# Redistribution of the previous group's sampling tiles over the phases of the current group, with its picture-load schedule

A Trainium2 kernel in raw Bass, reviewed for correctness before it was run.

## The reference

~~~python
import numpy as np
import jax
import jax.numpy as jnp
def _softmax(x, axis=-1):
    return jax.nn.softmax(x, axis=axis)
def _gelu(x):
    return jax.nn.gelu(x, approximate=True)
def _silu(x):
    return jax.nn.silu(x)
def _sigmoid(x):
    return jax.nn.sigmoid(x)
def _layernorm(x, axis=-1, eps=1e-05):
    m = jnp.mean(x, axis=axis, keepdims=True)
    v = jnp.var(x, axis=axis, keepdims=True)
    return (x - m) / jnp.sqrt(v + eps)
def _scatter_add(tgt, idx, src, axis=0):
    return tgt.at[idx].add(src)
def _segment_sum(src, seg, n):
    return jax.ops.segment_sum(src, seg, n)
kernel_name = 'mk_conv_preact_d4_conv_nchw64_r2_d1e8b8'
def setup_inputs(seed: int=0):
    np.random.seed(seed)
    _w = jnp.asarray
    def _rec_inputs():
        import jax
        import jax.numpy as jnp
        _gk = jax.random.key(seed)
        x = 7.22e-05 + 1 * jax.random.normal(jax.random.fold_in(_gk, 1), (32, 32, 32, 32), jnp.float32)
        return x
    x = _rec_inputs()
    def _L0_conv_setup():
        import jax, jax.numpy as jnp
        import numpy as np
        PS = 8
        E = 8
        def patchify(x, ps):
            B, C, h, w = x.shape
            nv, nh = (h // ps, w // ps)
            xp = jnp.pad(x, ((0, 0), (0, 0), (1, 1), (1, 1)))
            k = ps + 2
            iv = jnp.arange(nv)[:, None] * ps + jnp.arange(k)[None, :]
            ih = jnp.arange(nh)[:, None] * ps + jnp.arange(k)[None, :]
            win = xp[:, :, iv[:, None, :, None], ih[None, :, None, :]]
            return win.reshape(B * nv * nh, C, k, k)
        def unpatchify(y, h, w, ps):
            y = y[:, :, 1:-1, 1:-1]
            nv, nh = (h // ps, w // ps)
            C = y.shape[1]
            p = y.reshape(-1, C, nv * nh, ps * ps)
            B = p.shape[0]
            p = p.transpose(0, 1, 3, 2)
            p = p.reshape(B, C, ps, ps, nv, nh)
            p = p.transpose(0, 1, 4, 2, 5, 3)
            return p.reshape(B, C, h, w)
        key = jax.random.key(seed)
        k1, k2, k3 = jax.random.split(key, 3)
        C = 32
        x = jax.random.normal(k1, (32, C, 32, 32), dtype=jnp.float32)
        Wg = jax.random.normal(k2, (C, E), dtype=jnp.float32) * 0.05
        bg = jnp.zeros((E,), dtype=jnp.float32)
        Wexp = jax.random.normal(k3, (E, C, C, 3, 3), dtype=jnp.float32) * 0.05
        bexp = jnp.zeros((E, C), dtype=jnp.float32)
        return {'x': x, 'Wg': Wg, 'bg': bg, 'Wexp': Wexp, 'bexp': bexp}
    _L0_conv_all = _L0_conv_setup()
    _L0_conv_in = {k: v for k, v in _L0_conv_all.items() if k in ('Wg', 'bg', 'Wexp', 'bexp')}
    del _L0_conv_all
    def _L1_conv_setup():
        import jax, jax.numpy as jnp
        import numpy as np
        B, C_IN, H, W = (32, 32, 64, 64)
        C_OUT, E, K = (32, 4, 3)
        key = jax.random.key(seed)
        k1, k2, k3, k4 = jax.random.split(key, 4)
        x = jax.random.normal(k1, (B, C_IN, H, W), dtype=jnp.float32)
        w_route = jax.random.normal(k2, (E, C_IN), dtype=jnp.float32) * (1.0 / np.sqrt(C_IN))
        b_route = jax.random.normal(k3, (E,), dtype=jnp.float32) * 0.01
        fan_in = C_IN * K * K
        w_experts = jax.random.normal(k4, (E, C_OUT, C_IN, K, K), dtype=jnp.float32) * (1.0 / np.sqrt(fan_in))
        return {'x': x, 'w_route': w_route, 'b_route': b_route, 'w_experts': w_experts}
    _L1_conv_all = _L1_conv_setup()
    _L1_conv_in = {k: v for k, v in _L1_conv_all.items() if k in ('w_route', 'b_route', 'w_experts')}
    del _L1_conv_all
    def _L2_conv_setup():
        import jax, jax.numpy as jnp
        import numpy as np
        NUM_EMBEDDINGS = 512
        EMBEDDING_DIM = 32
        COMMITMENT_COST = 0.25
        key = jax.random.key(seed)
        k1, k2 = jax.random.split(key)
        B, D, H, W = (32, EMBEDDING_DIM, 32, 32)
        inputs = jax.random.normal(k1, (B, D, H, W), dtype=jnp.float32)
        lim = 1.0 / NUM_EMBEDDINGS
        codebook = jax.random.uniform(k2, (NUM_EMBEDDINGS, EMBEDDING_DIM), dtype=jnp.float32, minval=-lim, maxval=lim)
        return {'inputs': inputs, 'codebook': codebook}
    _L2_conv_all = _L2_conv_setup()
    _L2_conv_in = {k: v for k, v in _L2_conv_all.items() if k in ('codebook',)}
    del _L2_conv_all
    def _L3_conv_setup():
        import jax, jax.numpy as jnp
        import numpy as np
        K = 3
        def _bilinear_sample_one(img, px, py):
            C, H, W = img.shape
            x0 = jnp.floor(px)
            y0 = jnp.floor(py)
            x1 = x0 + 1.0
            y1 = y0 + 1.0
            wx1 = px - x0
            wx0 = 1.0 - wx1
            wy1 = py - y0
            wy0 = 1.0 - wy1
            def tap(xi, yi, w):
                valid = (xi >= 0) & (xi <= W - 1) & (yi >= 0) & (yi <= H - 1)
                xc = jnp.clip(xi, 0, W - 1).astype(jnp.int32)
                yc = jnp.clip(yi, 0, H - 1).astype(jnp.int32)
                v = img[:, yc, xc]
                return v * (w * valid)[None]
            return tap(x0, y0, wx0 * wy0) + tap(x1, y0, wx1 * wy0) + tap(x0, y1, wx0 * wy1) + tap(x1, y1, wx1 * wy1)
        key = jax.random.key(seed)
        k1, k2, k3 = jax.random.split(key, 3)
        N, C_in, C_out, H, W = (8, 32, 32, 64, 64)
        inputs = jax.random.normal(k1, (N, C_in, H, W), dtype=jnp.float32)
        w_grid = jax.random.normal(k2, (2 * K * K, C_in), dtype=jnp.float32) * 0.01
        b_grid = jnp.zeros((2 * K * K,), dtype=jnp.float32)
        w_conv = jax.random.normal(k3, (C_out, C_in, K, K), dtype=jnp.float32) / np.sqrt(C_in * K * K)
        return {'inputs': inputs, 'w_grid': w_grid, 'b_grid': b_grid, 'w_conv': w_conv}
    _L3_conv_all = _L3_conv_setup()
    _L3_conv_in = {k: v for k, v in _L3_conv_all.items() if k in ('w_grid', 'b_grid', 'w_conv')}
    del _L3_conv_all
    return {'x': x, 'L0_conv_Wg': _L0_conv_in['Wg'], 'L0_conv_bg': _L0_conv_in['bg'], 'L0_conv_Wexp': _L0_conv_in['Wexp'], 'L0_conv_bexp': _L0_conv_in['bexp'], 'L1_conv_w_route': _L1_conv_in['w_route'], 'L1_conv_b_route': _L1_conv_in['b_route'], 'L1_conv_w_experts': _L1_conv_in['w_experts'], 'L2_conv_codebook': _L2_conv_in['codebook'], 'L3_conv_w_grid': _L3_conv_in['w_grid'], 'L3_conv_b_grid': _L3_conv_in['b_grid'], 'L3_conv_w_conv': _L3_conv_in['w_conv']}
def reference(x, L0_conv_Wg, L0_conv_bg, L0_conv_Wexp, L0_conv_bexp, L1_conv_w_route, L1_conv_b_route, L1_conv_w_experts, L2_conv_codebook, L3_conv_w_grid, L3_conv_b_grid, L3_conv_w_conv):
    import jax
    import jax.numpy as jnp
    def _L0_conv_ref(x, Wg, bg, Wexp, bexp):
        import jax, jax.numpy as jnp
        import numpy as np
        PS = 8
        E = 8
        def patchify(x, ps):
            B, C, h, w = x.shape
            nv, nh = (h // ps, w // ps)
            xp = jnp.pad(x, ((0, 0), (0, 0), (1, 1), (1, 1)))
            k = ps + 2
            iv = jnp.arange(nv)[:, None] * ps + jnp.arange(k)[None, :]
            ih = jnp.arange(nh)[:, None] * ps + jnp.arange(k)[None, :]
            win = xp[:, :, iv[:, None, :, None], ih[None, :, None, :]]
            return win.reshape(B * nv * nh, C, k, k)
        def unpatchify(y, h, w, ps):
            y = y[:, :, 1:-1, 1:-1]
            nv, nh = (h // ps, w // ps)
            C = y.shape[1]
            p = y.reshape(-1, C, nv * nh, ps * ps)
            B = p.shape[0]
            p = p.transpose(0, 1, 3, 2)
            p = p.reshape(B, C, ps, ps, nv, nh)
            p = p.transpose(0, 1, 4, 2, 5, 3)
            return p.reshape(B, C, h, w)
        B, C, H, W = x.shape
        v_pad = PS - H % PS
        h_pad = PS - W % PS
        x = jnp.pad(x, ((0, 0), (0, 0), (0, v_pad), (0, h_pad)))
        h, w = (x.shape[2], x.shape[3])
        patched = patchify(x, PS)
        feat = patched.mean(axis=(2, 3))
        logits = feat @ Wg + bg
        probs = jax.nn.softmax(logits, axis=-1)
        routing = jax.nn.one_hot(jnp.argmax(logits, axis=-1), E, dtype=probs.dtype) * probs
        def expert(w_, b_):
            y = jax.lax.conv_general_dilated(patched, w_, (1, 1), 'SAME', dimension_numbers=('NCHW', 'OIHW', 'NCHW'))
            return jax.nn.relu(y + b_[None, :, None, None])
        outs = jax.vmap(expert)(Wexp, bexp)
        combined = jnp.einsum('ne,encij->ncij', routing, outs)
        y = unpatchify(combined, h, w, PS)
        return y[:, :, :H, :W]
    def _L1_conv_ref(x, w_route, b_route, w_experts):
        import jax, jax.numpy as jnp
        import numpy as np
        B, C_IN, H, W = (32, 32, 64, 64)
        C_OUT, E, K = (32, 4, 3)
        pooled = jnp.mean(x, axis=(2, 3))
        routing = jax.nn.sigmoid(pooled @ w_route.T + b_route)
        w_mixed = jnp.einsum('be,eoihw->boihw', routing, w_experts)
        def conv_one(xi, wi):
            return jax.lax.conv_general_dilated(xi[None], wi, window_strides=(1, 1), padding='SAME', dimension_numbers=('NCHW', 'OIHW', 'NCHW'))[0]
        y = jax.vmap(conv_one)(x, w_mixed)
        return y
    def _L2_conv_ref(inputs, codebook):
        import jax, jax.numpy as jnp
        import numpy as np
        NUM_EMBEDDINGS = 512
        EMBEDDING_DIM = 32
        COMMITMENT_COST = 0.25
        x = jnp.transpose(inputs, (0, 2, 3, 1))
        input_shape = x.shape
        flat = x.reshape(-1, EMBEDDING_DIM)
        distances = jnp.sum(flat * flat, axis=1, keepdims=True) + jnp.sum(codebook * codebook, axis=1) - 2.0 * flat @ codebook.T
        indices = jnp.argmin(distances, axis=1)
        quantized = codebook[indices].reshape(input_shape)
        quantized = x + jax.lax.stop_gradient(quantized - x)
        return jnp.transpose(quantized, (0, 3, 1, 2))
    def _L3_conv_ref(inputs, w_grid, b_grid, w_conv):
        import jax, jax.numpy as jnp
        import numpy as np
        K = 3
        def _bilinear_sample_one(img, px, py):
            C, H, W = img.shape
            x0 = jnp.floor(px)
            y0 = jnp.floor(py)
            x1 = x0 + 1.0
            y1 = y0 + 1.0
            wx1 = px - x0
            wx0 = 1.0 - wx1
            wy1 = py - y0
            wy0 = 1.0 - wy1
            def tap(xi, yi, w):
                valid = (xi >= 0) & (xi <= W - 1) & (yi >= 0) & (yi <= H - 1)
                xc = jnp.clip(xi, 0, W - 1).astype(jnp.int32)
                yc = jnp.clip(yi, 0, H - 1).astype(jnp.int32)
                v = img[:, yc, xc]
                return v * (w * valid)[None]
            return tap(x0, y0, wx0 * wy0) + tap(x1, y0, wx1 * wy0) + tap(x0, y1, wx0 * wy1) + tap(x1, y1, wx1 * wy1)
        N, C, H, W = inputs.shape
        k = K
        off = jnp.einsum('nchw,oc->nohw', inputs, w_grid) + b_grid[None, :, None, None]
        off = off.transpose(0, 2, 3, 1).reshape(N, H, W, k, k, 2)
        base_x = jnp.linspace(-1.0, 1.0, W)
        base_y = jnp.linspace(-1.0, 1.0, H)
        koff_x = jnp.linspace(-(k - 1) / (W - 1), (k - 1) / (W - 1), k)
        koff_y = jnp.linspace(-(k - 1) / (H - 1), (k - 1) / (H - 1), k)
        gx = base_x[None, None, :, None, None] + koff_x[None, None, None, None, :] + off[..., 0]
        gy = base_y[None, :, None, None, None] + koff_y[None, None, None, :, None] + off[..., 1]
        gx = gx.transpose(0, 1, 3, 2, 4).reshape(N, H * k, W * k)
        gy = gy.transpose(0, 1, 3, 2, 4).reshape(N, H * k, W * k)
        px = (gx + 1.0) * 0.5 * (W - 1)
        py = (gy + 1.0) * 0.5 * (H - 1)
        sampled = jax.vmap(_bilinear_sample_one)(inputs, px, py)
        out = jax.lax.conv_general_dilated(sampled, w_conv, window_strides=(k, k), padding='VALID', dimension_numbers=('NCHW', 'OIHW', 'NCHW'))
        return out
    def _gn(v, G=32, eps=1e-05):
        B_, C_, H_, W_ = v.shape
        g = v.reshape(B_, G, C_ // G, H_, W_)
        m = jnp.mean(g, axis=(2, 3, 4), keepdims=True)
        s = jnp.var(g, axis=(2, 3, 4), keepdims=True)
        return ((g - m) / jnp.sqrt(s + eps)).reshape(v.shape)
    def _ln_c(v, eps=1e-06):
        m = jnp.mean(v, axis=1, keepdims=True)
        s = jnp.var(v, axis=1, keepdims=True)
        return (v - m) / jnp.sqrt(s + eps)
    def _ln_t(v, eps=1e-05):
        m = jnp.mean(v, axis=-1, keepdims=True)
        s = jnp.var(v, axis=-1, keepdims=True)
        return (v - m) / jnp.sqrt(s + eps)
    def _to_tokens(v):
        B_, C_, H_, W_ = v.shape
        return v.reshape(B_, C_, H_ * W_).transpose(0, 2, 1)
    def _from_tokens(t, like):
        B_, C_, H_, W_ = like.shape
        return t.transpose(0, 2, 1).reshape(B_, C_, H_, W_)
    x = x + _L0_conv_ref(_gn(x), L0_conv_Wg, L0_conv_bg, L0_conv_Wexp, L0_conv_bexp)
    x = x + _L1_conv_ref(_gn(x), L1_conv_w_route, L1_conv_b_route, L1_conv_w_experts)
    x = x + _L2_conv_ref(_gn(x), L2_conv_codebook)
    x = x + _L3_conv_ref(_gn(x), L3_conv_w_grid, L3_conv_b_grid, L3_conv_w_conv)
    return x
_drawn_inputs = setup_inputs
def setup_inputs(seed=0):
    import zlib
    import numpy as np
    out = dict(_drawn_inputs(seed))
    spreads = {'L0_conv_bg': (0.0, 0.1), 'L0_conv_bexp': (0.0, 0.644), 'L3_conv_b_grid': (0.0, 0.1)}
    factors = {'L1_conv_w_route': 64.0, 'L1_conv_b_route': 8.0, 'L2_conv_codebook': 57.51}
    for name, (base, spread) in spreads.items():
        noise = np.random.default_rng([zlib.crc32(name.encode()), seed]).standard_normal(out[name].shape)
        drawn = base * np.exp(spread * noise) if base else spread * noise
        out[name] = jnp.asarray(drawn.astype(out[name].dtype))
    for name, factor in factors.items():
        out[name] = (out[name] * factor).astype(out[name].dtype)
    return out
~~~

## The kernel before

This version passed the check below.

Parts that the change does not touch are left out, as marked.

~~~python
from contextlib import ExitStack
import numpy as np
import concourse.bass as bass
from concourse import mybir
ALU = mybir.AluOpType
ACT = mybir.ActivationFunctionType
AX = mybir.AxisListType
F32 = mybir.dt.float32
U32 = mybir.dt.uint32
BF16 = mybir.dt.bfloat16
F16 = mybir.dt.float16
B, C, H, W = 32, 32, 32, 32
PIX = H * W
IMG = 4
GROUPS = B // IMG
P = IMG * C
PS = 8
NV = H // PS + 1
PATCHES = NV * NV
WIN = PS + 2
G0 = NV * PS + 2
WROW = WIN * WIN
CUT = PS * WIN
E0 = 8
HALF = 4
ROWN = NV * PS * PS
E1 = 4
G1 = W + 2
TAPS = 9
DENSE = 3
GT = TAPS - DENSE
BLK = 4
NBLK = W // BLK
XB = 4
KC = NBLK // XB
XW = BLK + 1
UNIT = 4
ZR = NBLK * DENSE
CODES = 512
CCH = CODES // 128
TILES = PIX // 128
CORN = 4
CHUNKS = -(-(W + 1) * G1 // 128)
TROWS = CHUNKS * 128
XP3 = TROWS + G1 + 2
ROW = GT * CORN * C
TC = TAPS * C
EPS = 1e-5
RING = 8
GROUP_TILES = 32
WHOLE = float(3 << 22)
FAR = 100.0
PARTS = 3
INPUTS = ["x", "Wg", "bg", "Wexp", "bexp", "w_route", "b_route", "w_mix", "codebook", "codebook_t",
          "w_grid", "b_grid", "w_conv", "ident", "pick_expert", "sum_experts", "same_image",
          "code_iota", "first_rank", "grid", "row_at", "column_at", "block_at"]
def build(nc, A):
    ctx = ExitStack()
    with ctx:
        def sb(name, shape, dt=F32):
            return ctx.enter_context(nc.sbuf_tensor(name, shape, dt))
        def bank(name):
            return ctx.enter_context(nc.psum_tensor(name, [128, 512], F32))
        def sem(name):
            return ctx.enter_context(nc.semaphore(name))
# ... lines 66 to 111 left out
        mx = sb("mx", [PATCHES, 3, IMG])
        rt_t = sb("rt_t", [IMG * E0, PATCHES])
        rtb = sb("rtb", [128, 2 * IMG, PATCHES])
        ex0 = sb("ex0", [128, IMG, 2, ROWN])
        blocks = sb("blocks", [128, 2 * NV * ROWN])
        win = blocks[:, 0:PATCHES * WROW].rearrange("p (n s) -> p n s", s=WROW)
        yc = blocks[:, 0:NV * ROWN]
        yb = blocks[:, NV * ROWN:2 * NV * ROWN]
        xp1 = sb("xp1", [128, G1 * G1])
        sm1 = sb("sm1", [128, 4, E1])
        mix = sb("mix", [128, TC])
        bd1 = sb("bd1", [128, TAPS, 128])
        xn2 = sb("xn2", [128, PIX])
        xs2 = sb("xs2", [128, IMG, 128])
        onehot = sb("onehot", [128, 2, CODES], BF16)
        onehot_t = sb("onehot_t", [128, 2, CODES], BF16)
        ident_b = sb("ident_b", [128, 128], BF16)
        top = sb("top", [128, 2, 8])
        code = sb("code", [128, 2, 8], U32)
        q2 = sb("q2", [128, PIX])
        xp3 = sb("xp3", [128, XP3])
        pos = sb("pos", [128, 2, IMG, TILES * TAPS])
        cell = sb("cell", [128, 2, IMG, TILES * TAPS])
        over = sb("over", [128, 2, IMG, TILES * TAPS])
        idx = sb("idx_sb", [128, 2, IMG, TILES, TAPS], U32)
        wq = sb("wq", [128, 2, IMG, TILES, GT * CORN])
        blk = sb("blk", [128, 2, IMG, TILES, DENSE])
        near = sb("near", [128, 2, IMG, TILES, DENSE, XW])
        tent = sb("tent", [128, 2, KC, DENSE, 128 * UNIT])
        picture = sb("picture", [128, 2, KC, XW * C])
        strip = sb("strip", [128, DENSE, XW, C])
        ring = sb("ring", [128, RING, ROW])
        pair = sb("pair", [128, GT, 2, C])
        samp = sb("samp", [128, 2, TC])
        samp_t = sb("samp_t", [128, 3, 128])
        fin = sb("fin", [128, PIX])
        P0, P1, P2, P3, P4, P5, PT, PO = [bank(f"bank{n}") for n in range(8)]
        PP = [P0, P1, P2, P3, P4]
        SCORES = [P0, P1, P3]
        CELLS = [P2, P3, P4]
        win_dram = nc.dram_tensor("windows", [IMG, C * PATCHES, WROW], F32).ap()
        sum_dram = nc.dram_tensor("window_means", [IMG, C * PATCHES], F32).ap()
        y_dram = nc.dram_tensor("y_patches", [IMG, C * PATCHES, PS * PS], F32).ap()
        table = [[nc.dram_tensor(f"cells_{h}_{i}", [TROWS, CORN * C], F32).ap() for i in range(IMG)] for h in range(2)]
        flat_dram = [[nc.dram_tensor(f"flat_{h}_{i}", [TROWS, C], F32).ap() for i in range(IMG)] for h in range(2)]
        z_dram = [[nc.dram_tensor(f"z_rows_{h}_{i}", [TILES // UNIT, ZR, 128 * UNIT], F32).ap() for i in range(IMG)]
                  for h in range(2)]
        loaded = sem("loaded")
        loaded_later = sem("loaded_later")
        zeroed = sem("zeroed")
        sq_ready = sem("sq_ready")
        norms_ready = sem("norms_ready")
        x_loaded = sem("x_loaded")
        x3_ready = sem("x3_ready")
        var_ready = sem("var_ready")
        sd_ready = sem("sd_ready")
        win_ready = sem("win_ready")
        win_out = [sem(f"win_out{i}") for i in range(IMG)]
        xs0_loaded = sem("xs0_loaded")
        wsum_ready = sem("wsum_ready")
        wsum_out = sem("wsum_out")
        feat_loaded = sem("feat_loaded")
        feat_turned = sem("feat_turned")
        feat_sb = sem("feat_sb")
        logit_ready = sem("logit_ready")
        diff_ready = sem("diff_ready")
        exp_ready = sem("exp_ready")
        route_ready = sem("route_ready")
        route_t = sem("route_t")
        route_t_sb = sem("route_t_sb")
        route_b = sem("route_b")
        conv0_done = sem("conv0_done")
        relu_done = sem("relu_done")
        gated = sem("gated")
        sum0_done = sem("sum0_done")
        yc_done = sem("yc_done")
        y_out = [sem(f"y_out{i}") for i in range(IMG)]
        y_in = sem("y_in")
        pooled = sem("pooled")
        rlog_ready = sem("rlog_ready")
        z_ready = sem("z_ready")
        ez_ready = sem("ez_ready")
        bd_ready = sem("bd_ready")
        conv1_done = sem("conv1_done")
        x2_ready = sem("x2_ready")
        xn2_ready = sem("xn2_ready")
        staged2 = sem("staged2")
        score_done = sem("score_done")
        onehot_ready = sem("onehot_ready")
        turned = sem("turned")
        turned_sb = sem("turned_sb")
        q_done = sem("q_done")
        qx_ready = sem("qx_ready")
        qx_turned = sem("qx_turned")
        xn3_ready = sem("xn3_ready")
        flat3_ready = sem("flat3_ready")
        off_done = sem("off_done")
        cells_t = sem("cells_t")
        cells_sb = sem("cells_sb")
        tabled = [sem(f"tabled{i}") for i in range(IMG)]
        idx_ready = sem("idx_ready")
        flat_out = [sem(f"flat_out{i}") for i in range(IMG)]
        rows_ready = sem("rows_ready")
        rows_turned = sem("rows_turned")
        rows_sb = sem("rows_sb")
        rows_out = [sem(f"rows_out{i}") for i in range(IMG)]
        tent_loaded = [sem(f"tent_loaded{u}") for u in range(2)]
        picture_loaded = [sem(f"picture_loaded{u}") for u in range(2)]
        tent_ready = sem("tent_ready")
        strip_done = sem("strip_done")
        consumed = sem("consumed")
        gathered = [sem(f"gathered{t}") for t in range(RING)]
        samp_ready = sem("samp_ready")
        samp_turned = sem("samp_turned")
        samp_sb = sem("samp_sb")
        conv3_done = sem("conv3_done")
        result_sb = sem("result_sb")
        fin_ready = sem("fin_ready")
        stored = [sem(f"stored{i}") for i in range(IMG)]
        block = ctx.enter_context(nc.Block())
        SLOTS = {"windows": (0, 1), "route": (1, 3), "conv1": (10, 13), "scores": (13, 14), "norm3": (16, 18),
                 "rest": (18, GROUP_TILES)}
        ROW_SLOTS = {0: {1: 3}, 1: {1: 4}, 2: {1: 5}, 3: {0: 6, 2: 7}, 4: {1: 8}}
        Y_SLOT = 9
        SCORE_SLOTS = {2: 14, 5: 15}
        @block.sync
        def _(sp):
            for dst, src in (
                (ident[:], A["ident"]), (pick[:], A["pick_expert"]), (sume[:], A["sum_experts"]),
                (same[:], A["same_image"]), (rank[:], A["first_rank"]), (grid[:], A["grid"]),
                (w0[:], A["Wexp"]), (bexp[:], A["bexp"]), (bg[:], A["bg"].partition_broadcast(PATCHES)),
                (row_at[:], A["row_at"]), (column_at[:], A["column_at"].partition_broadcast(128)),
                (block_at[:], A["block_at"].partition_broadcast(128)),
            ):
                sp.dma_start(dst, src).then_inc(loaded, 16)
            sp.wait_ge(zeroed, 1)
            for i in range(IMG):
                r = slice(C * i, C * (i + 1))
                sp.dma_start(wg[r, E0 * i:E0 * (i + 1)], A["Wg"]).then_inc(loaded, 16)
            for i in range(IMG):
                r = slice(C * i, C * (i + 1))
                sp.dma_start(wgrid[r, 2 * TAPS * i:2 * TAPS * (i + 1)], A["w_grid"]).then_inc(loaded, 16)
            def store(b, i):
                if b < 0:
                    return
                sp.wait_ge(fin_ready, IMG * b + i + 1)
                sp.dma_start(A["out"][P * b + C * i:P * b + C * (i + 1), :],
                             fin[C * i:C * (i + 1), :]).then_inc(stored[i], 16)
            def front(g):
                sp.wait_ge(wsum_ready, g + 1)
                sp.dma_start(sum_dram.rearrange("i (c n) -> (i c) n", c=C), wsum[:]).then_inc(wsum_out, 16)
                sp.wait_ge(wsum_out, 16 * (g + 1))
                sp.dma_start(feat[:].rearrange("n (i c) -> n i c", i=IMG),
                             sum_dram.rearrange("i (n c) -> n i c", c=C)).then_inc(feat_loaded, 16)
                sp.wait_ge(win_ready, g + 1)
                if g > 0:
                    sp.wait_ge(xs0_loaded, 16 * 3 * IMG * g)
                for i in range(IMG):
                    sp.dma_start(win_dram[i].rearrange("(c n) s -> c (n s)", c=C),
                                 win[C * i:C * (i + 1)].rearrange("p n s -> p (n s)")).then_inc(win_out[i], 16)
                if g > 0:
                    for i in range(IMG):
                        sp.wait_ge(tabled[i], 16 * g)
                        sp.wait_ge(flat_out[i], 16 * g)
                        sp.wait_ge(rows_out[i], 16 * g)
                for i in range(IMG):
                    sp.wait_ge(win_out[i], 16 * (g + 1))
                    for dy in range(3):
                        sp.dma_start(xs0[C * dy:C * (dy + 1), i, :, :],
                                     win_dram[i].rearrange("(p c) s -> c p s", c=C)[:, :, dy * WIN:dy * WIN + CUT]
                                     ).then_inc(xs0_loaded, 16)
                most = (NV - 1) * NV
                full = most * C // PATCHES
                for part, (rows, n0, n1, c0, c1) in enumerate(
                        ((NV - 1, 0, most, 0, full), (NV, most, PATCHES, full, C))):
                    sp.wait_ge(yc_done, NV * g + rows)
                    if part == 0 and g > 0:
                        sp.wait_ge(y_in, 16 * 2 * IMG * g)
                    for i in range(IMG):
                        sp.dma_start(y_dram[i].rearrange("(p c) s -> c p s", c=C)[:, n0:n1],
                                     yc[C * i:C * (i + 1), PS * PS * n0:PS * PS * n1].rearrange(
                                         "c (p s) -> c p s", s=PS * PS)).then_inc(y_out[i], 16)
                    for i in range(IMG):
                        sp.wait_ge(y_out[i], 16 * (2 * g + part + 1))
                        sp.dma_start(yb[C * i + c0:C * i + c1, :],
                                     y_dram[i].rearrange("(c n) s -> c (n s)", c=C)[c0:c1]).then_inc(y_in, 16)
                sp.wait_ge(cells_sb, CHUNKS * (g + 1))
                for i in range(IMG):
                    sp.dma_start(table[g % 2][i].rearrange("(n p) c -> p n c", p=128),
                                 cells[:, i].rearrange("p n q c -> p n (q c)")).then_inc(tabled[i], 16)
                for i in range(IMG):
                    sp.dma_start(flat_dram[g % 2][i].rearrange("(n p) c -> p n c", p=128),
                                 cells[:, i, :, 0, :]).then_inc(flat_out[i], 16)
                sp.wait_ge(rows_sb, 2 * (g + 1))
                for i in range(IMG):
                    sp.dma_start(z_dram[g % 2][i].rearrange("h r n -> r h n"),
                                 zrow[ZR * i:ZR * (i + 1), :].rearrange("r (h n) -> r h n", h=TILES // UNIT)
                                 ).then_inc(rows_out[i], 16)
                for i in range(IMG):
                    store(g - 1, i)
            for g in range(GROUPS):
                front(g)
            for i in range(IMG):
                store(GROUPS - 1, i)
            for i in range(IMG):
                sp.wait_ge(stored[i], 16 * GROUPS)
        @block.gpsimd
        def _(pool):
            for i in range(IMG):
                r = slice(C * i, C * (i + 1))
                pool.dma_start(wmix[r], A["w_mix"]).then_inc(loaded_later, 16)
                pool.dma_start(wroute[r], A["w_route"]).then_inc(loaded_later, 16)
            pool.dma_start(broute[:], A["b_route"].partition_broadcast(128)).then_inc(loaded_later, 16)
            pool.dma_start(cb2[0:C, :], A["codebook_t"]).then_inc(loaded_later, 16)
            pool.dma_start(codes[:].rearrange("p (k c) -> p k c", c=C),
                           A["codebook"].rearrange("(k p) c -> p k c", p=128)).then_inc(loaded_later, 16)
            pool.dma_start(iota_f, A["code_iota"]).then_inc(loaded_later, 16)
            pool.dma_start(bgrid[:], A["b_grid"].partition_broadcast(128)).then_inc(loaded_later, 16)
            for r in range(3):
                n = min(128, TC - 128 * r)
                pool.dma_start(wc[0:n, r, :], A["w_conv"][128 * r:128 * r + n, :]).then_inc(loaded_later, 16)
            for g in range(GROUPS):
                for n in range(GROUP_TILES):
                    i, t = divmod(n, TILES)
                    if t == 0:
                        pool.wait_ge(idx_ready, 2 * g + min(i, 1) + 1)
                        pool.wait_ge(tabled[i], 16 * (g + 1))
                    full = GROUP_TILES * g + n - RING + 1
                    if full > 0:
                        pool.wait_ge(consumed, full)
                    for k in range(GT):
                        pool.indirect_dma_start(
                            ring[:, n % RING, CORN * C * k:CORN * C * (k + 1)], None, table[g % 2][i],
                            bass.IndirectOffsetOnAxis(ap=idx[:, g % 2, i, t, k:k + 1], axis=0),
                        ).then_inc(gathered[n % RING], 16)
        @block.scalar
        def _(act):
            def load_x(g):
                if g == GROUPS:
                    return
                if g > 0:
                    act.wait_ge(x3_ready, g)
                act.dma_start(xres[:], A["x"][P * g:P * (g + 1), :]).then_inc(x_loaded, 16)
            def root(g, n):
                act.wait_ge(var_ready, 4 * g + n + 1)
                act.activation(sd[:], ve[:], ACT.Sqrt).then_inc(sd_ready, 1)
            def copy_result(b, n):
                N = GROUP_TILES * b + n
                i, t = divmod(n, TILES)
                r = slice(C * i, C * (i + 1))
                if t == 0 and b > 0:
                    act.wait_ge(stored[i], 16 * b)
                act.wait_ge(conv3_done, N + 1)
                act.copy(fin[r, 128 * t:128 * (t + 1)], PO[r, 0:128]).then_inc(result_sb, 1)
            def copy_samples(b, n):
                N = GROUP_TILES * b + n
                act.wait_ge(samp_turned, N + 1)
                if N > 0:
                    act.wait_ge(conv3_done, N)
                act.copy(samp_t[:, 0:2, :], PT[:, 0:256].rearrange("p (r n) -> p r n", r=2)).then_inc(samp_sb, 1)
                act.copy(samp_t[0:C, 2, :], PT[0:C, 256:384]).then_inc(samp_sb, 1)
            def load_tent(U):
                u = U % 2
                b, r = divmod(U, GROUP_TILES // UNIT)
                if b >= GROUPS:
                    return
                i, h = divmod(r, TILES // UNIT)
                if r < 2:
                    for j in range(IMG):
                        act.wait_ge(rows_out[j], 16 * (b + 1))
                if U >= 2:
                    act.wait_ge(strip_done, UNIT * (U - 1))
                src = z_dram[b % 2][i][h]
                src = bass.AP(src.tensor, src.offset, [[128 * UNIT * ZR // XB, XB], [0, H],
                                                       [1, 128 * UNIT * ZR // XB]])
                act.dma_start(tent[:, u].rearrange("p c d n -> p (c d n)"), src).then_inc(tent_loaded[u], 16)
            def load_picture(J):
                b, i = divmod(J, IMG)
                if b >= GROUPS:
                    return
                if i < 2:
                    for j in range(IMG):
                        act.wait_ge(flat_out[j], 16 * (b + 1))
                if J >= 2:
                    act.wait_ge(strip_done, TILES * (J - 1))
                src = flat_dram[b % 2][i]
                for q in range(XB):
                    at = src.offset + C * (G1 + 1 + BLK * q)
                    act.dma_start(picture[H * q:H * (q + 1), J % 2],
                                  bass.AP(src.tensor, at, [[G1 * C, H], [XB * BLK * C, KC], [1, XW * C]])
                                  ).then_inc(picture_loaded[J % 2], 16)
            def make_tent(U):
                if U >= GROUPS * GROUP_TILES // UNIT:
                    return
                act.wait_ge(tent_loaded[U % 2], 16 * (U // 2 + 1))
                for c in range(KC):
                    w = tent[:, U % 2, c].rearrange("p d n -> p (d n)")
                    act.activation(w, w, ACT.Abs, bias=row_at[:, 0:1])
                act.drain()
                for c in range(KC):
                    w = tent[:, U % 2, c].rearrange("p d n -> p (d n)")
                    act.activation(w, w, ACT.Relu, bias=1.0, scale=-1.0).then_inc(tent_ready, 1)
            def tiles(b, first, end):
                if b < 0:
                    return
                for n in range(first, end):
                    N = GROUP_TILES * b + n
                    if n > 0:
                        copy_result(b, n - 1)
                    if N % UNIT == UNIT - 1:
                        load_tent((N + 1) // UNIT + 1)
                    if N % TILES == TILES - 1:
                        load_picture((N + 1) // TILES + 1)
                    copy_samples(b, n)
                    if N % UNIT == 1:
                        make_tent(N // UNIT + 1)
                if end == GROUP_TILES:
                    copy_result(b, end - 1)
            def front(g):
                b = g - 1
                root(g, 0)
                tiles(b, *SLOTS["windows"])
                act.wait_ge(diff_ready, g + 1)
                act.activation(lg[:, 2], lg[:, 1], ACT.Exp).then_inc(exp_ready, 1)
                tiles(b, *SLOTS["route"])
                def relu(v, i):
                    n = IMG * (NV * g + v) + i
                    for h in range(2):
                        act.wait_ge(conv0_done, 2 * n + h + 1)
                        act.activation(ex0[:, i, h, :], PP[2 * (i % 2) + h][:, 0:ROWN], ACT.Relu,
                                       bias=bexp[:, h:h + 1]).then_inc(relu_done, 1)
                def sums(v):
                    act.wait_ge(sum0_done, NV * g + v + 1)
                    if v == 0:
                        for i in range(IMG):
                            act.wait_ge(win_out[i], 16 * (g + 1))
                    act.copy(yc[:, v * ROWN:(v + 1) * ROWN], P4[:, 0:ROWN]).then_inc(yc_done, 1)
                for v in range(NV):
                    for i in range(IMG):
                        if v > 0 and i == 0:
                            sums(v - 1)
                        relu(v, i)
                        if i in ROW_SLOTS[v]:
                            n = ROW_SLOTS[v][i]
                            tiles(b, n, n + 1)
                sums(NV - 1)
                tiles(b, Y_SLOT, Y_SLOT + 1)
                root(g, 1)
                act.wait_ge(z_ready, g + 1)
                act.activation(sm1[:, 2, :], sm1[:, 1, :], ACT.Exp, scale=-1.0).then_inc(ez_ready, 1)
                tiles(b, *SLOTS["conv1"])
                root(g, 2)
                tiles(b, *SLOTS["scores"])
                act.wait_ge(xn2_ready, g + 1)
                def stage(t, i):
                    n = IMG * (TILES * g + t) + i
                    if n >= IMG:
                        act.wait_ge(score_done, n - IMG + 1)
                    act.copy(xs2[0:C, i, :], xn2[C * i:C * (i + 1), 128 * t:128 * (t + 1)]).then_inc(staged2, 1)
                def turn(t, i):
                    n = IMG * (TILES * g + t) + i
                    act.wait_ge(turned, n + 1)
                    if n >= 2:
                        act.wait_ge(q_done, n - 1)
                    act.copy(onehot_t[:, i % 2, :], P2[:, :]).then_inc(turned_sb, 1)
                def codes_out(t):
                    act.wait_ge(q_done, IMG * (TILES * g + t + 1))
                    act.copy(qx[:, t, :], P4[:, 0:128]).then_inc(qx_ready, 1)
                for i in range(IMG):
                    stage(0, i)
                for t in range(TILES):
                    for i in range(IMG):
                        if t < TILES - 1:
                            stage(t + 1, i)
                        turn(t, i)
                        if i == 1 and t > 0:
                            codes_out(t - 1)
                    if t in SCORE_SLOTS:
                        tiles(b, SCORE_SLOTS[t], SCORE_SLOTS[t] + 1)
                codes_out(TILES - 1)
                root(g, 3)
                act.wait_ge(xn3_ready, g + 1)
                act.copy(xn2[:].rearrange("p (h w) -> p h w", w=W),
                         xp3[:, 0:G1 * G1].rearrange("p (h w) -> p h w", w=G1)[:, 1:H + 1, 1:W + 1]
                         ).then_inc(flat3_ready, 1)
                if g > 0:
                    for i in range(IMG):
                        act.wait_ge(tabled[i], 16 * g)
                for k in range(CHUNKS):
                    act.wait_ge(cells_t, CHUNKS * g + k + 1)
                    act.copy(cells[:, :, k], CELLS[k % 3][:].rearrange("p (q i c) -> p i q c", q=CORN, i=IMG)
                             ).then_inc(cells_sb, 1)
                load_x(g + 1)
                tiles(b, *SLOTS["norm3"])
                for h in range(2):
                    act.wait_ge(rows_turned, 2 * g + h + 1)
                    act.copy(zrow[:, 512 * h:512 * (h + 1)], PP[h][0:IMG * ZR, :]).then_inc(rows_sb, 1)
                tiles(b, *SLOTS["rest"])
                if g == 0:
                    for n in range(2):
                        load_tent(n)
                        load_picture(n)
                    make_tent(0)
            load_x(0)
            for g in range(GROUPS):
                front(g)
            tiles(GROUPS - 1, 0, GROUP_TILES)
        @block.vector
        def _(dve):
            def norm(g, n, src, dst):
                for h in range(2):
                    dve.bn_stats(stats[:, h, :], src[:, h * 512:(h + 1) * 512])
                dve.drain()
                dve.bn_aggr(mv[:], stats[:])
                dve.drain()
                dve.tensor_scalar(ve[:], mv[:, 1:2], EPS, None, ALU.add).then_inc(var_ready, 1)
                dve.wait_ge(sd_ready, 4 * g + n + 1)
                dve.reciprocal(nr[:, 0:1], sd[:])
                dve.drain()
                dve.tensor_tensor(nr[:, 1:2], ve[:], nr[:, 0:1], ALU.mult)
                dve.drain()
                dve.tensor_scalar(nr[:, 2:3], nr[:, 1:2], sd[:], 0.5, ALU.add, ALU.mult)
                dve.drain()
                dve.reciprocal(nr[:, 3:4], nr[:, 2:3])
                dve.drain()
                return dve.tensor_scalar(dst, src if len(dst.shape) == 2 else src.rearrange("p (h w) -> p h w", w=W),
                                         mv[:, 0:1], nr[:, 3:4], ALU.subtract, ALU.mult)
            dve.memset(wg[:], 0.0)
            dve.memset(wgrid[:], 0.0)
            dve.memset(xp0[:], 0.0)
            dve.drain()
            dve.sem_inc(zeroed, 1)
            def prepare():
# ... lines 545 to 566 left out
            def samples(b, n):
                N = GROUP_TILES * b + n
# ... lines 569 to 589 left out
            def add_x(b, i):
                dve.wait_ge(result_sb, GROUP_TILES * b + TILES * (i + 1))
                r = slice(C * i, C * (i + 1))
                dve.tensor_tensor(fin[r, :], fin[r, :], xfin[r, b % 2, :], ALU.add).then_inc(fin_ready, 1)
            def tiles(b, first, end):
                if b < 0:
                    return
                for n in range(first, end):
                    samples(b, n)
                    if n % TILES == 1 and n > TILES:
                        add_x(b, n // TILES - 1)
                if end == GROUP_TILES:
                    add_x(b, IMG - 1)
            def front(g):
# ... lines 604 to 622 left out
                m.then_inc(win_ready, 1)
                tiles(b, *SLOTS["windows"])
                if g == 0:
                    dve.wait_ge(loaded, LOADS)
# ... lines 627 to 655 left out
                if g == 0:
                    prepare()
                tiles(b, *SLOTS["route"])
                dve.drain()
                def gate(v, i):
# ... lines 661 to 665 left out
                for v in range(NV):
                    for i in range(IMG):
                        if i in ROW_SLOTS[v]:
                            n = ROW_SLOTS[v][i]
                            tiles(b, n, n + 1)
                        gate(v, i)
                tiles(b, Y_SLOT, Y_SLOT + 1)
                dve.wait_ge(y_in, 16 * 2 * IMG * (g + 1))
                for v in range(H // PS):
# ... lines 675 to 698 left out
                for i in range(IMG):
                    r = slice(C * i, C * (i + 1))
                    dve.tensor_copy(bd1[r, :, r], mix[r, :].rearrange("p (k o) -> p k o", o=C)).then_inc(bd_ready, 1)
                tiles(b, *SLOTS["conv1"])
                for h in range(2):
                    dve.wait_ge(conv1_done, 2 * g + h + 1)
# ... lines 705 to 709 left out
                norm(g, 2, xres[:], xn2[:]).then_inc(xn2_ready, 1)
                tiles(b, *SLOTS["scores"])
                def pair_of_units(t, i):
                    n = IMG * (TILES * g + t) + i
# ... lines 714 to 725 left out
                for t in range(TILES):
                    pair_of_units(t, 0)
                    pair_of_units(t, 2)
                    if t in SCORE_SLOTS:
                        tiles(b, SCORE_SLOTS[t], SCORE_SLOTS[t] + 1)
                for h in range(2):
                    c = slice(512 * h, 512 * (h + 1))
# ... lines 733 to 743 left out
                dve.tensor_copy(xfin[:, g % 2, :], xres[:]).then_inc(x3_ready, 1)
                tiles(b, *SLOTS["norm3"])
                dve.wait_ge(off_done, g + 1)
                def cells_of(i, j):
# ... lines 748 to 816 left out
                dve.drain()
                tiles(b, *SLOTS["rest"])
            for g in range(GROUPS):
                front(g)
            tiles(GROUPS - 1, 0, GROUP_TILES)
        @block.tensor
        def _(pe):
            def convolve(b, n):
                N = GROUP_TILES * b + n
# ... lines 826 to 834 left out
            def turn_samples(b, n):
                N = GROUP_TILES * b + n
# ... lines 837 to 841 left out
            def strips(N):
                if N >= GROUPS * GROUP_TILES:
                    return
                U, J = N // UNIT, N // TILES
# ... lines 846 to 853 left out
            def tiles(b, first, end):
                if b < 0:
                    return
                for n in range(first, end):
                    if n > 0:
                        convolve(b, n - 1)
                    turn_samples(b, n)
                    strips(GROUP_TILES * b + n + 1)
                if end == GROUP_TILES:
                    convolve(b, end - 1)
            def front(g):
                b = g - 1
                tiles(b, *SLOTS["windows"])
                pe.wait_ge(feat_loaded, 16 * (g + 1))
                if g == 0:
# ... lines 869 to 881 left out
                if g == 0:
                    pe.wait_ge(sq_ready, 1)
                    pe.matmul(P5[C:C + 1, :], negone[:], cbsq, start=True, stop=True).then_inc(norms_ready, 1)
                tiles(b, *SLOTS["route"])
                pe.wait_ge(xs0_loaded, 16 * 3 * IMG * (g + 1))
                pe.wait_ge(route_ready, 2 * g + 2)
# ... lines 888 to 907 left out
                for v in range(NV):
                    for i in range(IMG):
                        conv(v, i)
                        if v > 0 and i == 0:
                            add_up(v - 1)
                        if i in ROW_SLOTS[v]:
                            n = ROW_SLOTS[v][i]
                            tiles(b, n, n + 1)
                add_up(NV - 1)
                tiles(b, Y_SLOT, Y_SLOT + 1)
                pe.wait_ge(pooled, g + 1)
                pe.matmul(P0[:, 0:E1], same[:], sm1[:, 3, :], start=True, stop=True).then_inc(rlog_ready, 1)
                pe.wait_ge(bd_ready, IMG * (g + 1))
                grid1 = xp1[:].rearrange("p (h w) -> p h w", w=G1)
                first, end = SLOTS["conv1"]
                for h in range(2):
                    for k in range(TAPS):
# ... lines 925 to 930 left out
                tiles(b, first + 2, end)
                tiles(b, *SLOTS["scores"])
                pe.wait_ge(x2_ready, 2 * (g + 1))
                def scores(t, i):
                    n = IMG * (TILES * g + t) + i
                    pe.wait_ge(staged2, n + 1)
# ... lines 937 to 959 left out
                for t in range(TILES):
                    for i in range(IMG):
                        scores(t, i)
                        if i == 3 or t > 0:
                            turn(t if i == 3 else t - 1, (i - 3) % IMG)
                        if t > 0:
                            pick_code(t - 1, i)
                    if t - 1 in SCORE_SLOTS:
                        tiles(b, SCORE_SLOTS[t - 1], SCORE_SLOTS[t - 1] + 1)
                for t in range(TILES):
                    if t == 0:
# ... lines 971 to 988 left out
                for k in range(CHUNKS):
# ... lines 990 to 994 left out
                    m.then_inc(cells_t, 1)
                tiles(b, *SLOTS["norm3"])
                pe.wait_ge(rows_ready, g + 1)
                for t in range(TILES):
                    m = pe.transpose(PP[t // 4][0:IMG * ZR, 128 * (t % 4):128 * (t % 4 + 1)],
                                     z[:, t].rearrange("p i b d -> p (i b d)"), ident[:])
                    if t % 4 == 3:
                        m.then_inc(rows_turned, 1)
                tiles(b, *SLOTS["rest"])
                if g == 0:
                    strips(0)
            for g in range(GROUPS):
                front(g)
            tiles(GROUPS - 1, 0, GROUP_TILES)
LOADS = 16 * (12 + 2 * IMG)
LOADS_LATER = 16 * (2 * IMG + 5 + 3)
def constants():
# ... lines 1012 to 1025 left out
    return {
        "ident": np.eye(128, dtype=f),
        "pick_expert": pick,
        "sum_experts": np.tile(np.eye(C, dtype=f), (HALF, 1)),
        "same_image": np.kron(np.eye(IMG, dtype=f), np.ones((C, C), f)),
        "code_iota": np.tile(np.arange(CODES, dtype=f), (128, 1)),
        "first_rank": np.tile(np.arange(E0, 0, -1, dtype=f), (PATCHES, IMG, 1)),
# ... lines 1033 to 1037 left out
def kernel(**inputs):
# ... lines 1039 to 1059 left out
    aps = {k: nc.dram_tensor(f"in_{k}", arrays[f"in_{k}"].shape, mybir.dt.from_np(arrays[f"in_{k}"].dtype),
                             kind="ExternalInput").ap() for k in INPUTS}
    aps["out"] = nc.dram_tensor("out", (B * C, PIX), F32, kind="ExternalOutput").ap()
# ... lines 1063 to 1066 left out
~~~

## The change

The kernel overlaps the last layer of one group of four images with the first three layers of the next group by running its 32 sampling tiles in slots between phases. The change spreads those tiles more evenly: more go into the window, routing, patch-convolution and codebook-score phases, and the tail slot shrinks from 14 tiles to 5. Tile 23 now runs before the current group's cell rows exist. The picture loads therefore get an explicit table, and the two loads that read the next group's rows stay in the tail.

~~~diff
--- before.py
+++ after.py
@@ -228,13 +228,14 @@
         result_sb = sem("result_sb")
         fin_ready = sem("fin_ready")
         stored = [sem(f"stored{i}") for i in range(IMG)]
         block = ctx.enter_context(nc.Block())
-        SLOTS = {"windows": (0, 1), "route": (1, 3), "conv1": (10, 13), "scores": (13, 14), "norm3": (16, 18),
-                 "rest": (18, GROUP_TILES)}
-        ROW_SLOTS = {0: {1: 3}, 1: {1: 4}, 2: {1: 5}, 3: {0: 6, 2: 7}, 4: {1: 8}}
-        Y_SLOT = 9
-        SCORE_SLOTS = {2: 14, 5: 15}
+        SLOTS = {"windows": (0, 2), "route": (2, 5), "conv1": (15, 17), "scores": (17, 18), "norm3": (25, 27),
+                 "rest": (27, GROUP_TILES)}
+        ROW_SLOTS = {0: {1: 5, 3: 6}, 1: {1: 7, 3: 8}, 2: {1: 9, 3: 10}, 3: {1: 11, 3: 12}, 4: {1: 13}}
+        Y_SLOT = 14
+        PICTURE_SLOTS = {TILES - 1: 2, 2 * TILES - 1: 3, GROUP_TILES - 3: IMG, GROUP_TILES - 1: IMG + 1}
+        SCORE_SLOTS = {0: 18, 1: 19, 2: 20, 3: 21, 4: 22, 5: 23, 6: 24}
         @block.sync
         def _(sp):
             for dst, src in (
                 (ident[:], A["ident"]), (pick[:], A["pick_expert"]), (sume[:], A["sum_experts"]),
@@ -419,10 +420,10 @@
                     if n > 0:
                         copy_result(b, n - 1)
                     if N % UNIT == UNIT - 1:
                         load_tent((N + 1) // UNIT + 1)
-                    if N % TILES == TILES - 1:
-                        load_picture((N + 1) // TILES + 1)
+                    if n in PICTURE_SLOTS:
+                        load_picture(IMG * b + PICTURE_SLOTS[n])
                     copy_samples(b, n)
                     if N % UNIT == 1:
                         make_tent(N // UNIT + 1)
                 if end == GROUP_TILES:
~~~

## The check

The check is the build for the chip, then a run in the instruction-level simulator with its race detector on. The run must end, and the outputs must be finite and agree with the reference within bounds. The ways it can end:

A. it passes
B. a data race: two accesses to the same memory (SBUF, PSUM or DRAM) that nothing orders, a PSUM bank conflict among them
C. a semaphore race: a wait that different increments can meet, or an increment or clear that is not ordered with a wait and can change what the wait sees
D. deadlock or hang: instructions wait on each other for ever, whether the build finds the cycle, the simulator stops, or the run times out
E. NaN or inf turns up in an output or on the way
F. wrong values: finite, but they differ from the reference by more than the check allows
G. a read of memory that was never written or still holds another tile's data, or an access out of bounds
H. the build refuses the kernel: no space, an operand or instruction that the hardware rules do not allow, or a check of the builder such as low-precision accumulation
I. the chip stops the program with an error

## The review, before the run

**Coverage.** `GROUP_TILES` is 32. The slots give 0–1, 2–4, then 5–13 in the patch rows, 14, 15–16, 17, 18–24 in the score loop, 25–26 and 27–31. Each tile appears once and in order. PE runs its score slots at `if t - 1 in SCORE_SLOTS`, so it reaches keys 0..6 at t = 1..7; a key of 7 would be lost, and there is none. For conv1, `tiles(b, first + 2, end)` becomes the empty range 17..17. The two tiles must come from the omitted `h` loop, which supplied the first two of the old three.

**Loads that need the next group's rows (the first deadlock suspect).** These must sit in "rest", after ACT's cells and `zrow` copies.
- `load_picture` with i < 2 waits on `flat_out`. J = 4b+4 is now at n = 29 and J = 4b+5 at n = 31, both in "rest". The old trigger at n = 23 would now fall in score step 5 and hang; the table removes it.
- `load_tent` with r < 2 waits on `rows_out`. U = 8b+8 comes at n = 27, exactly the first tile of "rest", and U = 8b+9 at n = 31. At n = 23 it is U = 8b+7, with r = 7 and no such wait.
- `make_tent(8b+8)` is at n = 29, after its load. PE first needs that tent and picture 4b+4 in the `strips` call of tile 31.

**Picture buffers.** Loads 4b+2, +3, +4 and +5 keep their order, alternating the two slots, so the `picture_loaded` counts are unchanged. Load 4b+4 waits for `strip_done` ≥ 8(4b+3) = 32b+24, which covers the last reader of slot 0 (tile 23). Load 4b+5 waits for 32b+32, and strip 31 is issued in PE tile 30. Neither wait needs work that PE does later.

**Several tiles in one slot.** DVE tile n+1 needs the strip PE makes in tile n, so PE must reach the slot without DVE work from after it. "windows" grows from one tile to two: PE runs it first in `front`, and ACT's `root(g, 0)` needs only the earlier `var_ready`. "route" already held two tiles. "norm3" still holds two.

**Patch rows.** With slots at i = 1 and 3, PE runs conv(v,1), tile, conv(v,2), conv(v,3), tile. ACT has done relu(v,1) before its first tile, which frees the banks for conv(v,3). `add_up(v)` needs gate(v,3), which DVE issues after a tile needing only the preceding PE tile. No cycle forms.

**Score loop (least trusted).** A tile now follows almost every step.
- PE's tile n_t ends loop t+1 and needs `stage(t+1, *)` and `turn(t, 3)`, both issued by ACT before its own tile n_t.
- PE's scores(t+1,3) and turn(t+1,0) need DVE's pair (t+1,0). DVE reaches it after tile n_t, which needs nothing of PE later than the strip from PE tile n_t − 1, at the end of loop t (for t = 0, before the loop).
- `codes_out(t-1)` precedes ACT's tile at step t, so the P4 reuse is free.

The old keys 2 and 5 had this shape; consecutive keys add only the edge from PE tile n_{t-1}.

**`add_x`.** Inside the loop over tiles it runs at n = 9, 17 and 25 and needs results 7, 15 and 23, copied in ACT tiles 8, 16 and 24. Each is an earlier ACT slot: after relu(1,3), conv1, and score step 6.

**DRAM and buffer reuse.** `flat_dram`, `z_dram`, `table` and `xfin` alternate by group parity. ACT overwrites `cells` after waiting only on `tabled`; the flat store's read is covered by the `flat_out` wait, still in the previous "rest". `zrow` is likewise covered by the `rows_out` wait at n = 27. `fin` is guarded by `stored[i]`.

**PSUM.** Each phase had tiles before, and the tiles' own semaphores order their banks. The Trainium skill (PSUM — Partial Sum Buffer) counts conflicts by bank and quadrant, so a front phase borrowing a tile bank would matter; the visible front code for g > 0 uses only P0–P4. The bodies of `strips` and `turn_samples` are not shown.

**Numerics, shapes, last group.** The arithmetic is unchanged. In the last group, J = 32 and 33 return early.

Chances: A 0.92, B 0.02, C 0.01, D 0.03, E 0.003, F 0.01, G 0.004, H 0.002, I 0.001.

Forecast: A

## The result

The version passed the check. It also gave the right result on a Trainium2 chip.

## An earlier try

An earlier version of this change deadlocked:

~~~text
DeadlockException: Deadlock detected!
simulate(): machine quiescent with 8 timeline(s) still parked — deadlock:
  core 0 I-11600: parked on SemWait { wait: SyncWait { sync_type: semaphore, id: 148, ant_name: Some("turned"), wait_mode: sem_ge_imm, wait_value: Some(58), wait_reg: None }, receive_overhead_ns: 7 }
  core 0 I-11602: parked on DeviceAcquire { device: Engine { engine: DVE, component: WAIT_STAGE }, role: OTHER, parts: DeviceParts { mask: 65535, mode: 0 } }
  core 0 I-11604: parked on DeviceAcquire { device: Engine { engine: DVE, component: WAIT_STAGE }, role: OTHER, parts: DeviceParts { mask: 65535, mode: 0 } }
  core 0 I-11605: parked on DeviceAcquire { device: Engine { engine: DVE, component: WAIT_STAGE }, role: OTHER, parts: DeviceParts { mask: 65535, mode: 0 } }
  core 0 I-1387: parked on SemWait { wait: SyncWait { sync_type: semaphore, id: 162, ant_name: Some("idx_ready"), wait_mode: sem_ge_imm, wait_value: Some(3), wait_reg: None }, receive_overhead_ns: 8 }
  core 0 I-18989: parked on SemWait { wait: SyncWait { sync_type: semaphore, id: 145, ant_name: Some("staged2"), wait_mode: sem_ge_imm, wait_value: Some(61), wait_reg: None }, receive_overhead_ns: 12 }
[cut]
~~~

From that version to this one:

~~~diff
--- before.py
+++ after.py
@@ -223,22 +223,23 @@
         gathered = [sem(f"gathered{t}") for t in range(RING)]
         samp_ready = sem("samp_ready")
         samp_turned = sem("samp_turned")
         samp_sb = sem("samp_sb")
         conv3_done = sem("conv3_done")
         result_sb = sem("result_sb")
         fin_ready = sem("fin_ready")
         stored = [sem(f"stored{i}") for i in range(IMG)]
         block = ctx.enter_context(nc.Block())
-        SLOTS = {"windows": (0, 2), "route": (2, 5), "conv1": (15, 17), "scores": (17, 18), "norm3": (25, 28),
-                 "rest": (28, GROUP_TILES)}
+        SLOTS = {"windows": (0, 2), "route": (2, 5), "conv1": (15, 17), "scores": (17, 18), "norm3": (25, 27),
+                 "rest": (27, GROUP_TILES)}
         ROW_SLOTS = {0: {1: 5, 3: 6}, 1: {1: 7, 3: 8}, 2: {1: 9, 3: 10}, 3: {1: 11, 3: 12}, 4: {1: 13}}
         Y_SLOT = 14
+        PICTURE_SLOTS = {TILES - 1: 2, 2 * TILES - 1: 3, GROUP_TILES - 3: IMG, GROUP_TILES - 1: IMG + 1}
         SCORE_SLOTS = {0: 18, 1: 19, 2: 20, 3: 21, 4: 22, 5: 23, 6: 24}
         @block.sync
         def _(sp):
             for dst, src in (
                 (ident[:], A["ident"]), (pick[:], A["pick_expert"]), (sume[:], A["sum_experts"]),
                 (same[:], A["same_image"]), (rank[:], A["first_rank"]), (grid[:], A["grid"]),
                 (w0[:], A["Wexp"]), (bexp[:], A["bexp"]), (bg[:], A["bg"].partition_broadcast(PATCHES)),
                 (row_at[:], A["row_at"]), (column_at[:], A["column_at"].partition_broadcast(128)),
                 (block_at[:], A["block_at"].partition_broadcast(128)),
@@ -414,20 +415,20 @@
             def tiles(b, first, end):
                 if b < 0:
                     return
                 for n in range(first, end):
                     N = GROUP_TILES * b + n
                     if n > 0:
                         copy_result(b, n - 1)
                     if N % UNIT == UNIT - 1:
                         load_tent((N + 1) // UNIT + 1)
-                    if N % TILES == TILES - 1:
-                        load_picture((N + 1) // TILES + 1)
+                    if n in PICTURE_SLOTS:
+                        load_picture(IMG * b + PICTURE_SLOTS[n])
                     copy_samples(b, n)
                     if N % UNIT == 1:
                         make_tent(N // UNIT + 1)
                 if end == GROUP_TILES:
                     copy_result(b, end - 1)
             def front(g):
                 b = g - 1
                 root(g, 0)
                 tiles(b, *SLOTS["windows"])
~~~

## Which parts matter

Each of these was run through the same check:

- the change without its part at lines 423 to 424 (from `if N % TILES == TILES - 1:`) of the kernel before: deadlocked ("DeadlockException: Deadlock detected! / simulate(): machine quiescent with 8 timeline(s) still parked — deadlock: /   core 0 I-11600: parked on SemWait { wait: SyncWait { sync_type: semaphore, id: 148, ant_name: Some("turned"), wait_mode: sem_ge_imm, wait_value: Some(58), wait_reg: None }, receive_overhead_ns: 7 }")

## Why

**What decided it: the picture load at tile 23.** Before the change, ACT ran `load_picture((N + 1) // TILES + 1)` at tiles 7, 15, 23 and 31 of a group. Tile 23 lay in "rest", which was 18 to 31. Under the new slots it is `SCORE_SLOTS[5]`.

With b = 0 and g = 1, tile 23 would ask for picture 24 // 8 + 1 = 4, which is image 0 of group 1. Since `i < 2`, ACT would wait at `act.wait_ge(flat_out[j], 16 * (b + 1))`, where the load's own b is 1, for 32.

SP starts that flat store only after `sp.wait_ge(cells_sb, CHUNKS * (g + 1))`. The `cells_sb` increments of group 1 are ACT's own chunk copies, which stand after the score loop in ACT's `front`. So ACT would wait for SP, and SP for a later instruction of ACT.

**The runs confirm this.** The earlier try, and this version with the old trigger put back, both deadlocked with the same first parked line. The other parked lines below are from the log of the earlier try.

- The wait for `staged2` to reach 61 is PE's `pe.wait_ge(staged2, n + 1)` with n = 60 = 4·(8·1 + 7) + 0, so it is `scores(7, 0)`.
- ACT issues `stage(7, 0)` at the start of score step 6, just after the tile of step 5. That copy waits only for `scores(6, 0)`, which PE had already passed, so ACT never left that tile.
- The wait for `turned` to reach 58 cannot be ACT's `turn(6, 1)`, because ACT would already have issued `stage(7, 0)`. Its neighbours are parked on DVE's wait stage, which points to DVE. DVE's own wait would be among left-out lines.
- Pool's wait for `idx_ready` to reach 3 is its wait for image 0 of group 1.

ACT's own parked line is not among the printed ones.

**Why the new table holds.** `GROUP_TILES - 3: IMG` puts picture 4b+4 at tile 29, after the chunk copies. It waits for `strip_done` of 8·(4b+3) = 32b+24, and PE issues strip 23 in its tile 22. PE first needs the picture for strip 32b+32, which `strips(GROUP_TILES * b + n + 1)` requests in tile 31. Picture 4b+5 stays at tile 31. The order of loads and the two alternating slots are unchanged.

**Tent loads.** `load_tent` still fires where `N % UNIT == UNIT - 1`. At tile 27 it loads U = 8b+8, whose r = 0 makes it wait on `rows_out`. SP sends those rows only after `sp.wait_ge(rows_sb, 2 * (g + 1))`, and ACT's `zrow` copies stand between "norm3" and "rest". The earlier try had "norm3" as (25, 28), which put tile 27 ahead of those copies. By code order that closes a second cycle, but that run stopped at tile 23 first. The slot boundary alone was not run.

**Score loop.** A tile now follows steps 0 to 6. PE runs the tile of step t at the end of its loop t+1, so ACT must issue `stage(t + 1, i)` and `turn(t, 3)` before its own tile. It does, because `tiles(b, SCORE_SLOTS[t], SCORE_SLOTS[t] + 1)` follows the inner loop. DVE's tile n needs the strip of PE tile n − 1, at least one loop earlier. A key 7 would be run by ACT and DVE but not by PE, whose test `t - 1 in SCORE_SLOTS` ends at 6 (not run).

**Reuse of `cells` and `zrow`.** The waits on `flat_out` and `rows_out` for group g−1 are still in the previous "rest" (for g = 1, in the `if g == 0` loads right after it), before ACT overwrites these buffers.

**Not settled.** The bodies of `samples`, `strips`, `turn_samples` and `convolve` are left out. For their banks and buffers the passing runs are the main evidence. No run shows whether the new spread is faster.

## On a chip

The run on a Trainium2 chip also gave the right result, so nothing is known to be open here, though how many runs that covers is not shown. By the Trainium skill (PSUM — Partial Sum Buffer), two engines on one bank and quadrant at once give an error and mostly wrong data on the chip. Whether tiles and phases stay apart there under every timing rests on left-out lines and on the race detector.

## The review in hindsight

The forecast was right, and the deciding step is "The old trigger at n = 23 would now fall in score step 5 and hang; the table removes it." The run with the old trigger restored deadlocked, and the log of the earlier try, which has the same first parked line, shows PE parked where that reading puts it. The review also placed tile 27 as "exactly the first tile of "rest"", the boundary that moved between the earlier try and this version.

One statement is too strict: "These must sit in "rest", after ACT's cells and `zrow` copies." For pictures, `flat_out` needs only the `cells_sb` copies, which come before `tiles(b, *SLOTS["norm3"])`. By code order a picture load at tile 25 or 26 would also be free of this cycle (not run). Only the tent loads need the `zrow` copies. The difference does not touch the forecast.

## What to carry to other kernels

When pipelined work moves to an earlier phase, list the prefetches that ride on its index, and check each one's wait against what the same engine has still to do at the new place. A wait on a DMA closes a cycle if the DMA's issuer, before it issues that DMA, waits for a later instruction of the waiting engine. Follow the chain through the issuing queue, and compute the index where a prefetch crosses into the next group. The first parked line of a deadlock log may only be a consequence, so work back from the semaphore values to the instruction that was never issued.
